# A change to a kernel

A Trainium2 kernel in raw Bass. Each change is traced through the code before it is run; then its result is given, and at the end why.

## The inputs

From the reference program:

~~~python
kernel_name = 'mk_xattn_ffn_d2_seqx_r2_418c9f'
~~~

The reference program's inputs, by name, type and shape:

~~~text
x: float32 [8, 100, 512]
ctx_1024: float32 [8, 722, 512]
L0_xattn_q_w: float32 [512, 512]
L0_xattn_q_b: float32 [512]
L0_xattn_k_w: float32 [512, 512]
L0_xattn_k_b: float32 [512]
L0_xattn_v_w: float32 [512, 512]
L0_xattn_v_b: float32 [512]
L0_xattn_o_w: float32 [512, 512]
L0_xattn_o_b: float32 [512]
L0_ffn_gamma: float32 [512]
L0_ffn_beta: float32 [512]
L0_ffn_Wg: float32 [8, 512]
L0_ffn_bg: float32 [8]
L0_ffn_W1: float32 [8, 2048, 512]
L0_ffn_b1: float32 [8, 2048]
L0_ffn_W2: float32 [8, 512, 2048]
L0_ffn_b2: float32 [8, 512]
L1_xattn_ln_g: float32 [512]
L1_xattn_ln_b: float32 [512]
L1_xattn_Wq: float32 [512, 1024]
L1_xattn_Wkv: float32 [512, 2048]
L1_xattn_Wm: float32 [512, 1024]
L1_xattn_Wo: float32 [1024, 512]
L1_xattn_bo: float32 [512]
L1_ffn_w_router: float32 [8, 512]
L1_ffn_w_gate: float32 [8, 1024, 512]
L1_ffn_w_up: float32 [8, 1024, 512]
L1_ffn_w_down: float32 [8, 512, 1024]
L1_ffn_ln_gamma: float32 [512]
L1_ffn_ln_beta: float32 [512]
~~~

## The kernel

This version passes the check below. Parts that the changes do not touch are left out, as marked.

~~~python
from contextlib import ExitStack
import numpy as np
import concourse.bass as bass
from concourse import mybir
F32 = mybir.dt.float32
F32R = mybir.dt.float32r
I32 = mybir.dt.int32
U32 = mybir.dt.uint32
ALU = mybir.AluOpType
ACT = mybir.ActivationFunctionType
AX = mybir.AxisListType.X
B, T, D, S = 8, 100, 512, 722
DC = D // 128
E = 8
CAP = 256
PASSES = (2 * B * T + E * (CAP - 1)) // CAP
# ... lines 17 to 26 left out
EPS = 1e-5
NEG = -1.0e30
class Steps:
    def __init__(self, eng, sem, first=0):
        self.eng, self.sem, self.first, self.n = eng, sem, first, 0
    def note(self, ins):
        self.n += 1
        return ins.then_inc(self.sem, 1)
    def settle(self):
        self.eng.wait_ge(self.sem, self.first + self.n)
    def link(self, ins):
        self.note(ins)
        self.settle()
class Core:
    def __init__(self, nc, ctx, a):
        self.nc, self.ctx, self.a, self.sems = nc, ctx, a, []
        self.ps = ctx.enter_context(nc.psum_tensor("banks", [128, 8, 512], F32))
# ... lines 44 to 46 left out
        self.st = self.sb(ctx, "stats", [T, B, 6])
# ... lines 48 to 50 left out
        self.table = self.sb(ctx, "table", [1, 16], I32)
        self.rows = nc.dram_tensor("slot_rows", ((PASSES + 1) * CAP, D), F32, kind="Internal").ap()
        self.outs = nc.dram_tensor("slot_outs", (PASSES * CAP, D), F32, kind="Internal").ap()
    def sb(self, ctx, name, shape, dt=F32):
        return ctx.enter_context(self.nc.sbuf_tensor(name, shape, dt))
    def sem(self, name):
        self.sems.append(self.nc.alloc_semaphore(name=name))
        return self.sems[-1]
# ... lines 59 to 64 left out
def aggregate(k, own, st, mv, rs, var_ready, some=range(B)):
# ... lines 66 to 69 left out
    part = slice(some[0], some[-1] + 1)
    nc.vector.tensor_scalar(rs[:, part], mv[:, part, 1], EPS, None, ALU.add).then_inc(var_ready, 1)
def root(k, pool, rs, var_ready, rstd_ready, turn):
    pool.wait_ge(var_ready, turn)
    pool.tensor_tensor(rs, rs, k.nhalf[:, 0:rs.shape[1]], ALU.pow).then_inc(rstd_ready, 1)
def double_norm(k, dve, own, mv, rs, rs2, var_ready, rstd_ready):
# ... lines 76 to 78 left out
    nc.vector.tensor_scalar(rs2[:], rs2[:], EPS, None, ALU.add).then_inc(var_ready, 1)
# ... lines 80 to 83 left out
def attention_0(k):
    nc, a, ps = k.nc, k.a, k.ps
    with ExitStack() as c:
# ... lines 87 to 92 left out
        ctxT = [k.sb(c, f"a0_ctx{u}", [128, DC, T]) for u in range(2)]
# ... lines 94 to 98 left out
        P = [k.sb(c, f"a0_P{u}", [T, H0, T]) for u in range(2)]
        PT = [k.sb(c, f"a0_PT{u}", [T, H0, T]) for u in range(2)]
        yT = [k.sb(c, f"a0_yT{u}", [128, DC, T]) for u in range(2)]
        st = k.sb(c, "a0_st", [T, B, 6])
        mv = k.sb(c, "a0_mv", [T, B, 2])
        rs = k.sb(c, "a0_rs", [T, B])
        own_s, va, ri = k.sem("a0_stats_own"), k.sem("a0_variance"), k.sem("a0_rstd")
# ... lines 106 to 114 left out
        ctx_in = [k.sem(f"a0_ctx_in{u}") for u in range(2)]
# ... lines 116 to 121 left out
        own_v, own_a = k.sem("a0_dve_own"), k.sem("a0_act_own")
# ... lines 123 to 134 left out
        with nc.Block() as block:
            @block.sync
            def _(sp):
# ... lines 138 to 141 left out
                def load(b, u):
                    sp.wait_ge(m["v"], done_before(b))
                    src = a["ctxT"][bass.ds(b, 1)].rearrange("b (c p) s -> p (b c) s", p=128)
                    sp.dma_start(ctxT[u][:], src[:, :, 0:T]).then_inc(ctx_in[u], 16)
# ... lines 146 to 159 left out
            def _(pool):
# ... lines 161 to 178 left out
                pool.wait_ge(zeroed, 16 * (2 * PASSES + 1))
            @block.tensor
            def _(pe):
                for n in "t q kk v s y o".split():
                    pe.sem_inc(m[n], AHEAD)
                pe.wait_ge(made, 5)
                def turn(b, u, first=False):
                    pe.wait_ge(m["xn"], done(b))
                    if not first:
                        pe.wait_ge(pts, 4 * b - 3)
                    for cc in range(DC):
                        mm = nc.tensor.transpose(ps[:, 6, T * cc:T * cc + T],
                                                 xn[u][:, 128 * cc:128 * cc + 128], k.ident[0:T, 0:T])
                    mm.then_inc(m["t"], 1)
                def projections(b, u, first=False):
# ... lines 194 to 204 left out
                    pe.wait_ge(ctx_in[u], 8 * (b - u) + 16)
# ... lines 206 to 281 left out
            def _(dve):
                for n in "xn xT qs ks vs nm p os".split():
                    dve.sem_inc(m[n], AHEAD)
# ... lines 285 to 292 left out
                def normalise_rows(b, u):
                    dve.wait_ge(m["t"], done_before(b))
                    nc.vector.tensor_scalar(xn[u][:], at(k.x, b), at(mv, b)[:, 0:1], rs[:, bass.ds(b, 1)],
                                            ALU.subtract, ALU.mult).then_inc(m["xn"], 1)
# ... lines 297 to 300 left out
                def queries(b, u):
                    dve.wait_ge(m["q"], done(b))
                    nc.vector.tensor_tensor(qT[u][:], ps[:, 7, 0:DC * T].rearrange("p (c t) -> p c t", c=DC),
                                            bc(qb[:], T), ALU.add).then_inc(m["qs"], 1)
                def keys(b, u):
                    dve.wait_ge(m["kk"], done(b))
                    for r in range(4):
                        q = slice(32 * r, 32 * r + 32)
                        ins = nc.vector.tensor_tensor(kD[u][q, :, r, :],
                                                      ps[q, 4, 0:DC * T].rearrange("p (c t) -> p c t", c=DC),
                                                      bc(kb[q, :], T), ALU.add)
                    ins.then_inc(m["ks"], 1)
                def values(b, u):
                    dve.wait_ge(m["v"], done(b))
                    nc.vector.tensor_tensor(v[u][:], ps[0:T, 5, :], vb[:], ALU.add).then_inc(m["vs"], 1)
# ... lines 316 to 325 left out
                def normalise(b, u, own):
                    dve.wait_ge(m["e"], done(b))
                    own.link(nc.vector.reciprocal(rinv[:], sums[u][:]))
                    nc.vector.tensor_tensor(P[u][:], P[u][:], bc(rinv[:], T), ALU.mult).then_inc(m["p"], 1)
                def add_output(b, own):
# ... lines 331 to 333 left out
                    nc.vector.tensor_tensor(xb, xb, ob[:], ALU.add).then_inc(m["os"], 1)
                    dve.wait_ge(m["os"], done(b))
                    nc.vector.bn_stats(at(k.st, b), xb)
                def head():
                    own = Steps(dve, own_v)
                    dve.wait_ge(ri, 1)
# ... lines 340 to 347 left out
                    dve.wait_ge(ri, 2)
# ... lines 349 to 370 left out
            def _(act):
                act.sem_inc(m["e"], AHEAD)
                act.sem_inc(m["ys"], AHEAD)
                act.sem_inc(pts, 2)
                def exponents(b, u):
                    act.wait_ge(m["nm"], done(b))
                    act.wait_ge(m["p"], done_before(b))
                    for h in range(H0):
                        ins = nc.scalar.activation(P[u][:, h, :], P[u][:, h, :], ACT.Exp, bias=nmax[u][:, h:h + 1],
                                                   scale=HD0 ** -0.5, accum_out=sums[u][:, h:h + 1])
                    ins.then_inc(m["e"], 1)
# ... lines 382 to 395 left out
def route(k, layer, rows):
    nc, a, ps = k.nc, k.a, k.ps
    L = f"r{layer}_"
    with ExitStack() as c:
# ... lines 400 to 404 left out
        mv = k.sb(c, L + "mv", [T, B, 2])
        rs = k.sb(c, L + "rs", [T, B])
# ... lines 407 to 415 left out
        before = k.sb(c, L + "before", [T, B + 1, E])
# ... lines 417 to 419 left out
        passno = k.sb(c, L + "passno", [1, PASSES + 1, E])
        tf = k.sb(c, L + "tf", [1, 16])
        w_in = k.sem(L + "w_in")
        made = k.sem(L + "const")
        norm = k.sem(L + "rows_ready")
        t_done, x_done = k.sem(L + "transposed"), [k.sem(f"{L}xT_ready{u}") for u in range(2)]
# ... lines 426 to 432 stand in the diff
            def _(sp):
                sp.dma_start(wg[:], a[f"Wg{layer}"].rearrange("(c p) e -> p c e", p=128)).then_inc(w_in, 16)
                if layer == 0:
# ... lines 436 to 439 left out
            def _(pool):
# ... lines 441 to 443 left out
                pool.iota(passno[:], pattern=[[1, PASSES + 1], [0, E]], base=0, channel_multiplier=0,
                          allow_small_or_imprecise_dtypes=True).then_inc(made, 1)
                pool.wait_ge(made, 3)
                pool.affine_select(out=upper[:], in_=ones[:], compare_op=ALU.is_gt, fill=0.0,
                                   base=0, pattern=[[1, T]], channel_multiplier=-1).then_inc(made, 1)
# ... lines 449 to 454 stand in the diff
                    pe.wait_ge(norm, b + 1)
                    if b >= 4:
                        pe.wait_ge(x_done[b % 2], b // 2 - 1)
# ... lines 458 to 467 left out
                mm.then_inc(lg, 1)
# ... lines 469 to 474 left out
            def _(dve):
                own = Steps(dve, own_v)
                aggregate(k, own, k.st, mv, rs, va)
                dve.wait_ge(ri, 1)
                if layer == 0:
                    double_norm(k, dve, own, mv, rs, rs2, va, ri)
# ... lines 481 to 483 left out
                for b in range(B):
                    nc.vector.tensor_scalar(rows[:, b, :], k.x[:, b, :], mv[:, b, 0:1], scale[:, b:b + 1],
                                            ALU.subtract, ALU.mult).then_inc(norm, 1)
                if layer == 0:
                    dve.wait_ge(w_in, 64)
                for b in range(1, B, 2):
                    dve.wait_ge(t_done, b + 1)
                    if layer == 0:
                        for cc in range(DC):
                            ins = nc.vector.tensor_scalar(xT[:, b, cc, :], ps[:, b % 4, T * cc:T * cc + T],
                                                          gam[:, cc:cc + 1], bet[:, cc:cc + 1], ALU.mult, ALU.add)
                    else:
                        ins = nc.vector.tensor_copy(xT[:, b].rearrange("p c t -> p (c t)"), ps[:, b % 4, 0:DC * T])
                    ins.then_inc(x_done[1], 1)
# ... lines 498 to 504 left out
                dve.wait_ge(lg, 1)
                dve.wait_ge(made, 4)
                logits = ps[0:T, 4, 0:B * E].rearrange("p (b e) -> p b e", e=E)
                if layer == 0:
                    own.link(nc.vector.tensor_tensor(pr[:], logits, bg[:].unsqueeze(1).broadcast_to([T, B, E]), ALU.add))
                    own.link(nc.vector.tensor_reduce(sm[:], pr[:], AX, ALU.max))
                    nc.vector.tensor_tensor(pr[:], pr[:], bc(sm[:], E), ALU.subtract).then_inc(ex, 1)
# ... lines 512 to 517 left out
                for j in range(2):
# ... lines 519 to 522 left out
                    own.link(nc.vector.tensor_tensor(k.oh[j][:], bc(sm[:], E),
                                                     rev[:].unsqueeze(1).broadcast_to([T, B, E]), ALU.is_equal))
                    if j == 0:
                        own.link(nc.vector.scalar_tensor_tensor(out=pr[:], in0=k.oh[0][:], scalar=-3.0e38, in1=pr[:],
                                                                op0=ALU.mult, op1=ALU.add))
                nc.vector.tensor_tensor(sel[:], k.oh[0][:], k.oh[1][:], ALU.add).then_inc(sel_r, 1)
                if layer == 0:
                    own.link(nc.vector.tensor_tensor(sm[:], m1[:, 0, :], m1[:, 1, :], ALU.add))
                    own.link(nc.vector.tensor_scalar(sm[:], sm[:], 1e-8, None, ALU.add))
                    own.link(nc.vector.reciprocal(sm[:], sm[:]))
                    for j in range(2):
                        own.note(nc.vector.tensor_tensor(k.wt[:, j, :], m1[:, j, :], sm[:], ALU.mult))
                else:
                    nc.vector.tensor_tensor(sm[:], m1[:, 1, :], m1[:, 0, :], ALU.subtract).then_inc(ex, 1)
                    dve.wait_ge(exd, 1)
                    own.link(nc.vector.tensor_scalar(rs[:], sm[:], 1.0, None, ALU.add))
                    own.link(nc.vector.reciprocal(k.wt[:, 0, :], rs[:]))
                    own.note(nc.vector.tensor_tensor(k.wt[:, 1, :], k.wt[:, 0, :], sm[:], ALU.mult))
                own.note(nc.vector.memset(before[:, 0, :], 0.0))
                own.note(nc.vector.memset(start[:, 0:1], 0.0))
                own.link(nc.vector.memset(npass[:], 0.0))
                dve.wait_ge(cnt, 1)
                for b in range(B):
                    own.link(nc.vector.tensor_tensor(before[:, b + 1, :], before[:, b, :], ps[0:T, 6, E * b:E * b + E],
                                                     ALU.add))
                for n in range(-(-B * T // CAP)):
                    own.link(nc.vector.scalar_tensor_tensor(out=npass[:], in0=before[:, B, :], scalar=float(n * CAP),
# ... lines 550 to 555 stand in the diff
                own.link(nc.vector.tensor_tensor(pr[:], pr[:], ps[0:T, 5, 0:B * E].rearrange("p (b e) -> p b e", e=E),
                                                 ALU.add))
                for j in range(2):
# ... lines 559 to 572 stand in the diff
                    act.wait_ge(w_in, 64)
                for b in range(0, B, 2):
                    act.wait_ge(t_done, b + 1)
                    if layer == 0:
                        for cc in range(DC):
                            ins = nc.scalar.activation(xT[:, b, cc, :], ps[:, b % 4, T * cc:T * cc + T], ACT.Identity,
                                                       bias=bet[:, cc:cc + 1], scale=gam[:, cc:cc + 1])
                    else:
                        ins = nc.scalar.copy(xT[:, b].rearrange("p c t -> p (c t)"), ps[:, b % 4, 0:DC * T])
                    ins.then_inc(x_done[0], 1)
# ... lines 583 to 587 left out
def experts(k, layer, rows_in, s1=None):
    nc, a, ps = k.nc, k.a, k.ps
    L = f"e{layer}_"
    gated = layer == 1
    FG = 2 if gated else 4
    NB = 4 * FG
# ... lines 594 to 600 left out
    with ExitStack() as c:
# ... lines 602 to 605 left out
        xf = k.sb(c, L + "xf", [128, DC, CAP])
# ... lines 607 to 619 left out
        t_done, xf_v, xf_a = k.sem(L + "transposed"), k.sem(L + "xf_dve"), k.sem(L + "xf_act")
# ... lines 621 to 631 left out
        with nc.Block() as block:
            @block.sync
            def _(sp):
# ... lines 635 to 660 left out
                if s1 is not None:
                    for n in range(s1.AHEAD):
                        sp.dma_start(s1.ahead(n), s1.chunk(a, n)).then_inc(ahead, 16)
                    sp.dma_start(s1.gam[:], a["ln_g"]).then_inc(ahead, 16)
                    sp.dma_start(s1.bet[:], a["ln_b"]).then_inc(ahead, 16)
                    sp.wait_ge(ahead, 64)
            @block.gpsimd
            def _(pool):
# ... lines 669 to 674 left out
                pool.sem_inc(y_free, 1)
                with pool.Fori(0, n) as j:
# ... lines 677 to 681 left out
                    pool.sem_inc(y_free, 1)
            @block.tensor
            def _(pe):
                n = pe.value_load(last, min_val=LEAST, max_val=PASSES)
                pe.sem_inc(t_done, 1)
                pe.sem_inc(up_done, USED)
                pe.sem_inc(out_done, USED)
                def turn(j):
                    pe.wait_ge(x_in, j * 16 + 16)
                    pe.wait_ge(xf_v, j + 1)
                    pe.wait_ge(xf_a, j + 1)
                    for s in range(2):
                        for cc in range(DC):
                            mm = nc.tensor.transpose(ps[:, 6 + s, 128 * cc:128 * cc + 128],
                                                     xs[:, s, 128 * cc:128 * cc + 128], k.ident[:])
                    mm.then_inc(t_done, 1)
# ... lines 698 to 734 left out
            def _(dve):
                n = dve.value_load(last, min_val=LEAST, max_val=PASSES)
                dve.sem_inc(xf_v, 1)
                dve.sem_inc(xl_done, 1)
                dve.sem_inc(lo_done, Q)
                dve.sem_inc(h_done, 4)
                dve.sem_inc(y_v, 1)
                if gated:
                    dve.sem_inc(f_done, 4)
# ... lines 744 to 750 left out
                def rows(j):
                    dve.wait_ge(t_done, j + 2)
                    dve.wait_ge(xl_done, j + 1)
                    if gated:
                        ins = nc.vector.tensor_copy(xf[:, :, 0:128], ps[:, 6, :].rearrange("p (c t) -> p c t", c=DC))
                    else:
                        for cc in range(DC):
                            ins = nc.vector.tensor_scalar(xf[:, cc, 0:128], ps[:, 6, 128 * cc:128 * cc + 128],
                                                          gam[:, cc:cc + 1], bet[:, cc:cc + 1], ALU.mult, ALU.add)
                    ins.then_inc(xf_v, 1)
                def rows_low(j):
                    dve.wait_ge(xh_done, j + 1)
                    nc.vector.tensor_tensor(xl[:], xf[:], xh[:].bitcast(F32), ALU.subtract).then_inc(xl_done, 1)
# ... lines 764 to 767 left out
                with dve.Fori(0, n) as j:
                    for kb in range(NB):
                        dve.wait_ge(out_done, NB * j + USED + kb - 3)
                        if gated:
                            dve.wait_ge(a_done, NB * j + kb + 1 + 2)
                            nc.vector.tensor_tensor(hf[kb % 4][:], gt[kb % 2][:], ps[:, 2 + kb % 2, 0:CAP],
                                                    ALU.mult).then_inc(f_done, 1)
# ... lines 775 to 777 left out
                        nc.vector.tensor_tensor(hl[kb % 4][:], hf[kb % 4][:], hh[kb % 4][:].bitcast(F32),
                                                ALU.subtract).then_inc(h_done, 1)
# ... lines 780 to 788 left out
            def _(act):
                n = act.value_load(last, min_val=LEAST, max_val=PASSES)
                act.sem_inc(xf_a, 1)
                act.sem_inc(y_a, 1)
                if gated:
                    act.sem_inc(a_done, 2)
                else:
                    act.sem_inc(f_done, 4)
                    act.wait_ge(c_in, 48)
                def high(j, g, i):
                    q = g * CH + i
                    act.wait_ge(w_in[q], j * 16 + 16)
                    act.wait_ge(out_done if i == OUT else up_done, NB * j + 4 * g + 4)
                    nc.scalar.copy(hi[g % 2][i][:], raw[q % RAW][:]).then_inc(hi_done, 1)
                def rows(j):
                    act.wait_ge(t_done, j + 2)
                    act.wait_ge(xl_done, j + 1)
                    if gated:
                        ins = nc.scalar.copy(xf[:, :, 128:256], ps[:, 7, :].rearrange("p (c t) -> p c t", c=DC))
                    else:
                        for cc in range(DC):
                            ins = nc.scalar.activation(xf[:, cc, 128:256], ps[:, 7, 128 * cc:128 * cc + 128],
                                                       ACT.Identity, bias=bet[:, cc:cc + 1], scale=gam[:, cc:cc + 1])
                    ins.then_inc(xf_a, 1)
                def rows_high(j):
                    act.wait_ge(xf_v, j + 2)
                    act.wait_ge(xf_a, j + 2)
                    act.wait_ge(up_done, NB * j + USED)
                    nc.scalar.copy(xh[:], xf[:]).then_inc(xh_done, 1)
                for i in range(CH):
                    high(0, 0, i)
                rows(0)
                rows_high(0)
                with act.Fori(0, n) as j:
                    e = 0 if gated else act.value_load(k.table[0:1, bass.ds(j, 1)], min_val=0, max_val=E - 1)
                    for kb in range(NB):
# ... lines 825 to 832 left out
                        for dj, g, i in next_chunks(kb):
                            high(j + dj, g, i)
                        if kb == NB - 3:
                            rows(j + 1)
                    rows_high(j + 1)
                    act.wait_ge(out_done, NB * j + USED + NB)
                    act.wait_ge(y_free, j + 1)
                    nc.scalar.copy(y[:, 1, :], ps[:, 5, :]).then_inc(y_a, 1)
# ... lines 841 to 846 stand in the diff
        dT = k.sb(c, L + "dT", [T + E, B, T])
        w8 = k.sb(c, L + "w8", [T, 2, B, E])
        lg = k.sb(c, L + "lg", [T, D])
        lb = k.sb(c, L + "lb", [T, D])
        z = k.sb(c, L + "z", [T, B, D])
        mv = k.sb(c, L + "mv", [T, B, 2])
        rs = k.sb(c, L + "rs", [T, B])
# ... lines 854 to 856 left out
        dr, added = k.sem(L + "diagonals"), k.sem(L + "added")
        own_v = k.sem(L + "dve_own")
        fin, stored = k.sem(L + "out_ready"), k.sem(L + "stored")
        va, ri = k.sem(L + "variance"), k.sem(L + "rstd")
        with nc.Block() as block:
            @block.sync
            def _(sp):
                if layer == 0:
                    sp.dma_start(y[T:T + E, 1], a["b2"].unsqueeze(1).broadcast_to([E, B, D])).then_inc(c_in, 16)
                else:
                    sp.dma_start(lg[:], a["gam1"].partition_broadcast(T)).then_inc(c_in, 16)
# ... lines 868 to 873 left out
            def _(pool):
                for b in range(B):
                    for j in range(2):
                        pool.indirect_dma_start(out=y[0:T, j, b, :], out_offset=None, in_=k.outs[:, :],
# ... lines 878 to 884 stand in the diff
                    for b in range(B):
                        pe.wait_ge(dr, b + 1)
                        mm = nc.tensor.transpose(ps[0:T + E, b // 4, T * (b % 4):T * (b % 4) + T], dg[:, 1, b, :],
                                                 k.ident[0:T, 0:T])
# ... lines 889 to 891 left out
                for b in range(B):
# ... lines 893 to 896 left out
                    nc.tensor.matmul(ps[0:T, b, :], *second, start=False, stop=True).then_inc(added, 1)
            @block.vector
            def _(dve):
                own = Steps(dve, own_v)
                if layer == 0:
                    for j in range(2):
                        own.note(nc.vector.tensor_tensor(w8[:, j], k.oh[j][:], bc(k.wt[:, j, :], E), ALU.mult))
                    own.settle()
                    own.link(nc.vector.tensor_tensor(dg[:, 1, :, T:T + E], w8[:, 0], w8[:, 1], ALU.add))
                for b in range(B):
                    for j in range(2):
                        ins = nc.vector.tensor_scalar(dg[:, j, b, 0:T], k.ident[0:T, 0:T], k.wt[:, j, b:b + 1], None,
                                                      ALU.mult)
                    ins.then_inc(dr, 1)
                if layer == 0:
                    dve.wait_ge(wt, 1)
                    for g in range(2):
                        ins = nc.vector.tensor_copy(dT[:, 4 * g:4 * g + 4, :].rearrange("p b t -> p (b t)"),
                                                    ps[0:T + E, g, 0:4 * T])
                    ins.then_inc(wc, 1)
                if layer == 0:
                    for b in range(B):
                        dve.wait_ge(added, b + 1)
                        own.link(nc.vector.tensor_tensor(k.x[:, b, :], k.x[:, b, :], ps[0:T, b, :], ALU.add))
                        nc.vector.bn_stats(k.st[:, b, :], k.x[:, b, :])
                else:
# ... lines 923 to 939 stand in the diff
    AHEAD = 2
    def __init__(self, k, ctx):
        nc = k.nc
        self.q = nc.dram_tensor("own_q", (2, B, 128, IC, T), F32, kind="Internal").ap()
        self.kk = nc.dram_tensor("own_k", (2, B, 128, IC, T), F32, kind="Internal").ap()
        self.v = nc.dram_tensor("own_v", (B, T, INNER), F32, kind="Internal").ap()
        self.wo = k.sb(ctx, "a1_wo", [128, IC, D])
        self.gam = k.sb(ctx, "a1_gam", [128, DC])
# ... lines 948 to 953 stand in the diff
    def chunk(a, n):
        w, first = [(a["Wq"], 0), (a["Wkv"], 0), (a["Wkv"], INNER), (a["Wm"], 0)][n // 2]
        first += 512 * (n % 2)
        return w[:, first:first + 512].rearrange("(c p) n -> p c n", p=128)
def project(k, s1):
    nc, a, ps = k.nc, k.a, k.ps
    N = 4 * T
    with ExitStack() as c:
        CHUNKS = 8
        later = [k.sb(c, f"p_raw{n}", [128, DC, 512]) for n in range(4)]
        raw = [s1.ahead(n) if n < s1.AHEAD else later[n % 4][:] for n in range(CHUNKS)]
# ... lines 965 to 967 left out
        xf = k.sb(c, "p_xf", [128, DC, B * T])
# ... lines 969 to 973 left out
        scale = (HD1 ** -0.5, 1.0)
        mv = k.sb(c, "p_mv", [T, B, 2])
        rs = k.sb(c, "p_rs", [T, B])
# ... lines 977 to 990 stand in the diff
            def _(sp):
                sp.sem_inc(st_free, 2)
                for n in range(s1.AHEAD, CHUNKS):
# ... lines 994 to 999 stand in the diff
                root(k, pool, rs2[:], va, ri, 2)
                for t, n in ((s1.q, 0), (s1.kk, 1)):
                    for i in range(2):
                        for half in range(2):
# ... lines 1004 to 1010 stand in the diff
                            pool.sem_inc(st_free, 1)
                for n in range(2):
                    for b in range(B):
                        u = b % 2
                        pool.wait_ge(v_st[u], 4 * n + b // 2 + 1)
                        pool.dma_start(s1.v[b][:, 512 * n:512 * n + 512], vst[u][:]).then_inc(v_out[u], 16)
                for u in range(2):
                    pool.wait_ge(v_out[u], 16 * B)
# ... lines 1019 to 1033 stand in the diff
                        for half in range(2):
                            if t == 0 and i == 0:
# ... lines 1036 to 1043 stand in the diff
                                for n, (w, x, cc) in enumerate(terms):
                                    mm = nc.tensor.matmul(ps[:, m, 0:N], w[:, cc, 128 * m:128 * m + 128],
# ... lines 1046 to 1051 stand in the diff
                        if n == 0 and b < 4:
                            pe.wait_ge(st_lo, 4 + 32 - 3 + b)
                        else:
                            pe.wait_ge(v_st[b % 2], 4 * n + b // 2 - 1)
                        terms = [(x, w, cc) for cc in range(DC)
                                 for x, w in ((xh, hi[n]), (xh, lo[n]), (xl, hi[n]))]
                        for q, (x, w, cc) in enumerate(terms):
# ... lines 1059 to 1070 left out
            def _(dve):
                own = Steps(dve, own_v)
                dve.sem_inc(st_lo, 4)
                aggregate(k, own, k.st, mv, rs, va)
                dve.wait_ge(ri, 1)
                double_norm(k, dve, own, mv, rs, rs2, va, ri)
                def low_of(n, dst, top):
                    dve.wait_ge(hi_done, n + 1)
                    nc.vector.tensor_tensor(dst, raw[n],
                                            top.bitcast(F32), ALU.subtract).then_inc(lo_done, 1)
                def rows_low(b):
                    dve.wait_ge(xh_r, b + 1)
                    nc.vector.tensor_tensor(xl[:, :, T * b:T * b + T], xf[:, :, T * b:T * b + T],
                                            xh[:, :, T * b:T * b + T].bitcast(F32), ALU.subtract).then_inc(xl_r, 1)
# ... lines 1085 to 1091 stand in the diff
                    if b >= 2:
                        dve.wait_ge(t_done, b - 1)
                    nc.vector.tensor_scalar(xn[b % 2][:], k.x[:, b, :], mv[:, b, 0:1], rs2[:, b:b + 1],
                                            ALU.subtract, ALU.mult).then_inc(xn_r, 1)
                    if b >= 1:
                        rows_scaled(b - 1)
                    if b >= 2:
                        rows_low(b - 2)
                    if b == 4:
                        low_of(0, lo[0][:], hi[0][:])
                rows_scaled(B - 1)
                rows_low(B - 2)
                rows_low(B - 1)
                for t in range(2):
                    for i in range(2):
                        for half in range(2):
                            for m in range(4):
                                job = 8 * i + 4 * half + m
                                dve.wait_ge(st_hi, 16 * t + job + 1)
                                nc.vector.scalar_tensor_tensor(
                                    out=stl[half][:, :, m, :], in0=ps[:, m, 0:N].rearrange("p (b t) -> p b t", t=T),
                                    scalar=scale[t], in1=sth[half][:, :, m, :].bitcast(F32),
                                    op0=ALU.mult, op1=ALU.subtract).then_inc(st_lo, 1)
                            if half == 0:
                                if i == 0:
                                    low_of(2 * t + 1, lo[1][:], hi[1][:])
                                else:
# ... lines 1119 to 1134 stand in the diff
                    act.wait_ge(xf_v, b + 1)
                    nc.scalar.copy(xh[:, :, T * b:T * b + T], xf[:, :, T * b:T * b + T]).then_inc(xh_r, 1)
                    if b == 0:
                        nc.scalar.copy(hi[0][:], raw[0]).then_inc(hi_done, 1)
                def high(n, dst):
                    if n >= s1.AHEAD:
                        act.wait_ge(w_in[n], 16)
                    nc.scalar.copy(dst, raw[n]).then_inc(hi_done, 1)
                for t in range(2):
                    for i in range(2):
                        for half in range(2):
                            act.wait_ge(st_free, 4 * t + 2 * i + half + 1)
                            for m in range(4):
                                job = 8 * i + 4 * half + m
                                act.wait_ge(pj, 16 * t + job + 8 + 1)
                                nc.scalar.activation(sth[half][:, :, m, :], ps[:, m, 0:N].rearrange("p (b t) -> p b t", t=T),
                                                     ACT.Identity, scale=scale[t]).then_inc(st_hi, 1)
                            if half == 0:
                                if i == 0:
                                    act.wait_ge(pj, 16 * t + 8)
                                    high(2 * t + 1, hi[1][:])
                                else:
                                    act.wait_ge(pj, 16 * t + 16)
                                    high(2 * t + 2, hi[0][:])
# ... lines 1159 to 1168 stand in the diff
def attend(k, s1):
    nc, a, ps = k.nc, k.a, k.ps
    NB = len(MB)
    NV = 2 * NB
    ORDER = [(0, 0), (1, 0), (0, 1), (1, 1)] + [(nb, g) for nb in range(2, NB) for g in range(2)]
    FINAL = [max(n for n in range(NV) if ORDER[n][0] == nb) for nb in range(NB)]
    MIDDLE = {0: 0, 1: 2, 2: 3, 3: 5, 4: 7, 5: 9, 6: 11}
    END = {0: 1, 2: 4, 3: 6, 4: 8, 5: 10}
    SPLIT = {0: (1, 2), 1: (1, 3), 2: (1, 4), 3: (1, 5), 6: (2, 0), 7: (2, 1)}
    WIDE = [(0, 512), (512, KEYS - 512)]
# ... lines 1179 to 1185 stand in the diff
        kT = [k.sb(c, f"a1_kT{u}", [128, 2, KEYS], F32R) for u in range(SLOTS)]
        v = [k.sb(c, f"a1_v{u}", [128, len(KB1), INNER]) for u in range(2)]
        P = [k.sb(c, f"a1_P{u}", [T, KEYS]) for u in range(4)]
        PT = [k.sb(c, f"a1_PT{u}", [128, len(KB1), T]) for u in range(4)]
# ... lines 1190 to 1195 left out
        craw_in = [k.sem(f"a1_craw_in{u}") for u in range(3)]
# ... lines 1197 to 1202 left out
        ri, pn, pt = k.sem("a1_rinv"), k.sem("a1_prob"), k.sem("a1_prob_turned")
# ... lines 1204 to 1206 left out
        od, os_, own_v = k.sem("a1_o"), k.sem("a1_added"), k.sem("a1_dve_own")
# ... lines 1208 to 1224 left out
        with nc.Block() as block:
            @block.sync
            def _(sp):
                def context(b, nb):
                    b, nb = b + nb // NB, nb % NB
                    if type(b) is int and b >= B:
                        return
                    first, size = MB[nb][0] - T, MB[nb][1]
                    after(sp, cl_done, NB * b + nb - 2)
                    src = a["ctxT"][bass.ds(b, 1)].rearrange("b (c p) s -> p (b c) s", p=128)
                    sp.dma_start(craw[nb % 3][:, :, 0:size], src[:, :, first:first + size])\
                        .then_inc(craw_in[nb % 3], 16)
                def own(b, m):
# ... lines 1238 to 1242 left out
                    for two in range(2):
                        r = slice(64 * two, 64 * two + 64)
                        sp.dma_start(qD[s][r, :, two, :].bitcast(F32),
                                     s1.q[:, bass.ds(b, 1), r, m, :].rearrange("n b p t -> p (n b) t"))\
                            .then_inc(qk_in[s], 16)
                    sp.dma_start(kT[s][:, :, 0:T].bitcast(F32),
                                 s1.kk[:, bass.ds(b, 1), :, m, :].rearrange("n b p t -> p (n b) t"))\
                        .then_inc(qk_in[s], 16)
                def own_values(b, u):
# ... lines 1252 to 1259 stand in the diff
                own_values(0, 0)
                own_values(1, 1)
                sp.dma_start(s1.wo[:], a["Wo"].rearrange("(c p) n -> p c n", p=128)).then_inc(o_in, 16)
                sp.dma_start(bo[:], a["bo"].partition_broadcast(T)).then_inc(o_in, 16)
                for nb in range(3, NB + 4):
                    context(0, nb)
                def step(b, u, m, left):
                    if left >= 0:
                        own(b, m + SLOTS - 1)
                    if m in SPLIT and left >= SPLIT[m][0]:
                        context(b + SPLIT[m][0], SPLIT[m][1] + 2)
# ... lines 1271 to 1278 left out
            def _(pe):
                def values(b, n, bank):
                    nb, g = ORDER[n]
                    size = MB[nb][1]
                    pe.wait_ge(cl_done, NB * b + nb + 1)
                    terms = [(x, w, cc) for cc in range(DC) for x, w in
                             ((ch[nb % 3], s1.wm[0]), (ch[nb % 3], s1.wm[1]), (cl[nb % 3], s1.wm[0]))]
# ... lines 1286 to 1316 left out
                def turn(p, m, two):
                    h = 2 * p + two
                    pe.wait_ge(pn, h + 1)
                    after(pe, pt_v, h)
                    after(pe, pt_a, h)
                    for n, (first, size) in enumerate(KB1):
                        mm = nc.tensor.transpose(ps[0:size, 4 + n // 5, T * (n % 5):T * (n % 5) + T],
                                                 P[(2 * m + two) % 4][:, first:first + size], k.ident[0:T, 0:T])
                    mm.then_inc(pt, 1)
# ... lines 1326 to 1386 left out
            def copy_values(eng, copy, done, b, u, n, bank):
                nb, g = ORDER[n]
                size = MB[nb][1]
                eng.wait_ge(val, NV * b + n + 1)
                copy(v[u][0:size, 1 + nb, 512 * g:512 * g + 512], ps[0:size, bank, :]).then_inc(done, 1)
# ... lines 1392 to 1399 left out
            def _(dve):
                dve.sem_inc(os_, 1)
                def split(b, nb):
                    b, nb = b + nb // NB, nb % NB
                    size = MB[nb][1]
                    dve.wait_ge(ch_done, NB * b + nb + 1)
                    nc.vector.tensor_tensor(cl[nb % 3][:, :, 0:size], craw[nb % 3][:, :, 0:size],
                                            ch[nb % 3][:, :, 0:size].bitcast(F32), ALU.subtract).then_inc(cl_done, 1)
# ... lines 1408 to 1410 left out
                def keys(p, m):
                    s = m % SLOTS
                    dve.wait_ge(th, p + 1)
                    nc.vector.tensor_tensor(kT[s][:, 1, T:KEYS], two_banks(4)[:, 0:S],
                                            kT[s][:, 0, T:KEYS].bitcast(F32), ALU.subtract).then_inc(tl, 1)
# ... lines 1416 to 1420 left out
                def normalise(p, m, two):
                    h = 2 * m + two
                    dve.wait_ge(ex, 2 * p + two + 1)
                    nc.vector.reciprocal(rinv[:, h:h + 1], sums[:, h:h + 1]).then_inc(ri, 1)
                    dve.wait_ge(ri, 2 * p + two + 1)
# ... lines 1426 to 1431 left out
                def step(b, u, m, left):
# ... lines 1433 to 1453 left out
                    if m == 1 and exists(p - 2):
                        xb = at(k.x, b - 1)
                        dve.wait_ge(od, b)
                        nc.vector.tensor_tensor(xb, xb, ps[0:T, 6, :], ALU.add).then_inc(own_v, 1)
                        dve.wait_ge(own_v, b)
                        nc.vector.tensor_tensor(xb, xb, bo[:], ALU.add).then_inc(os_, 1)
# ... lines 1460 to 1465 left out
            def _(act):
                act.sem_inc(ys, 2)
                def split(b, nb):
                    b, nb = b + nb // NB, nb % NB
                    size = MB[nb][1]
                    act.wait_ge(craw_in[nb % 3], 32 * b + 16 * (nb // 3) + 16)
                    pb, pn_ = (b, nb - 3) if nb >= 3 else (b - 1, nb + 3)
                    after(act, val, NV * pb + FINAL[pn_] + 1)
                    nc.scalar.copy(ch[nb % 3][:, :, 0:size], craw[nb % 3][:, :, 0:size]).then_inc(ch_done, 1)
# ... lines 1475 to 1514 left out
def build(nc, a):
    with ExitStack() as ctx:
        k = Core(nc, ctx, a)
        def routed(layer, s1=None):
# ... lines 1519 to 1526 left out
        with ExitStack() as shared:
            s1 = Attention1(k, shared)
# ... lines 1529 to 1570 left out
~~~

## The check

Each version is built for the chip and then run in the instruction-level simulator with its race detector on. The run must end, and the outputs must be finite and agree with the reference within bounds. A version can fail by a data race, a semaphore race, a deadlock, NaN or inf, wrong values, a read of memory that it has not written, or a refusal by the build. The simulator fills memory that was never written with NaN and refuses most reads of bytes that still belong to an earlier tile.

## Change 1, to the kernel above

~~~diff
--- before.py
+++ after.py
@@ -426,7 +426,7 @@
         lg = k.sem(L + "logits")
         ex, exd = k.sem(L + "exp_asked"), k.sem(L + "exp_done")
         sel_r, cnt = k.sem(L + "chosen"), k.sem(L + "counted")
-        own_v = k.sem(L + "dve_own")
+        own_v, own_p, started = k.sem(L + "dve_own"), k.sem(L + "pool_own"), k.sem(L + "first_passes")
         va, ri = k.sem(L + "variance"), k.sem(L + "rstd")
         with nc.Block() as block:
             @block.sync
@@ -449,6 +449,18 @@
                 root(k, pool, rs[:], va, ri, 1)
                 if layer == 0:
                     root(k, pool, rs2[:], va, ri, 2)
+                own = Steps(pool, own_p)
+                own.note(pool.memset(tf[:], 0.0))
+                pool.wait_ge(started, 1)
+                own.link(pool.tensor_tensor(passno[:], passno[:],
+                                            start[0:1, 1:E + 1].unsqueeze(1).broadcast_to([1, PASSES + 1, E]), ALU.is_ge))
+                for half in (4, 2, 1):
+                    own.link(pool.tensor_tensor(passno[:, :, 0:half], passno[:, :, 0:half],
+                                                passno[:, :, half:2 * half], ALU.add))
+                own.link(pool.tensor_copy(tf[:, 0:PASSES + 1], passno[:, :, 0]))
+                own.link(pool.tensor_scalar(tf[:], tf[:], float(E - 1), None, ALU.min))
+                own.link(pool.tensor_copy(tf[:, 15:16], start[0:1, E:E + 1]))
+                own.link(pool.tensor_copy(k.table[:], tf[:]))
             @block.tensor
             def _(pe):
                 for b in range(B):
@@ -550,6 +562,7 @@
                                                             in1=npass[:], op0=ALU.is_gt, op1=ALU.add))
                 for e in range(E):
                     own.link(nc.vector.tensor_tensor(start[:, e + 1:e + 2], start[:, e:e + 1], npass[:, e:e + 1], ALU.add))
+                dve.sem_inc(started, 1)
                 own.link(nc.vector.scalar_tensor_tensor(out=pr[:], in0=start[:, 0:E].unsqueeze(1).broadcast_to([T, B, E]),
                                                         scalar=float(CAP), in1=before[:, 0:B, :],
                                                         op0=ALU.mult, op1=ALU.add))
@@ -559,14 +572,6 @@
                     own.link(nc.vector.tensor_tensor(t1[:], pr[:], k.oh[j][:], ALU.mult))
                     own.link(nc.vector.tensor_reduce(slotf[:, j, :], t1[:], AX, ALU.add))
                 own.note(nc.vector.tensor_copy(k.slot[:], slotf[:]))
-                own.link(nc.vector.tensor_tensor(passno[:], passno[:],
-                                                 start[0:1, 1:E + 1].unsqueeze(1).broadcast_to([1, PASSES + 1, E]), ALU.is_ge))
-                own.note(nc.vector.memset(tf[:], 0.0))
-                own.settle()
-                own.link(nc.vector.tensor_reduce(tf[:, 0:PASSES + 1], passno[:], AX, ALU.add))
-                own.link(nc.vector.tensor_scalar(tf[:], tf[:], float(E - 1), None, ALU.min))
-                own.link(nc.vector.tensor_copy(tf[:, 15:16], start[0:1, E:E + 1]))
-                own.link(nc.vector.tensor_copy(k.table[:], tf[:]))
             @block.scalar
             def _(act):
                 if layer == 0:
@@ -841,6 +846,7 @@
 def combine(k, layer):
     nc, a, ps = k.nc, k.a, k.ps
     L = f"c{layer}_"
+    EARLY = B - 2
     with ExitStack() as c:
         y = k.sb(c, L + "y", [T + E, 2, B, D])
         dg = k.sb(c, L + "dg", [T, 2, B, T + E])
@@ -878,7 +884,8 @@
                                                 in_offset=bass.IndirectOffsetOnAxis(ap=k.slot[:, j, b:b + 1], axis=0))\
                             .then_inc(y_in[b], 16)
                 if layer == 1:
-                    root(k, pool, rs[:], va, ri, 1)
+                    root(k, pool, rs[:, 0:EARLY], va, ri, 1)
+                    root(k, pool, rs[:, EARLY:B], va, ri, 2)
             @block.tensor
             def _(pe):
                 if layer == 0:
@@ -923,17 +930,18 @@
                     dve.wait_ge(c_in, 32)
                     for b in range(B):
                         own.note(nc.vector.tensor_tensor(k.x[:, b, :], k.x[:, b, :], lb[:], ALU.add))
+                    for n, part in enumerate((slice(0, EARLY), slice(EARLY, B))):
+                        for b in range(B)[part]:
+                            dve.wait_ge(added, b + 1)
+                            own.link(nc.vector.bn_stats(k.st[:, b, :], ps[0:T, b, :]))
+                            own.link(nc.vector.bn_aggr(mv[:, b, :], k.st[:, b, :]))
+                            own.note(nc.vector.scalar_tensor_tensor(out=z[:, b, :], in0=ps[0:T, b, :],
+                                                                    scalar=mv[:, b, 0:1], in1=lg[:],
+                                                                    op0=ALU.subtract, op1=ALU.mult))
+                        own.settle()
+                        nc.vector.tensor_scalar(rs[:, part], mv[:, part, 1], EPS, None, ALU.add).then_inc(va, 1)
                     for b in range(B):
-                        dve.wait_ge(added, b + 1)
-                        own.link(nc.vector.bn_stats(k.st[:, b, :], ps[0:T, b, :]))
-                        own.link(nc.vector.bn_aggr(mv[:, b, :], k.st[:, b, :]))
-                        own.note(nc.vector.scalar_tensor_tensor(out=z[:, b, :], in0=ps[0:T, b, :],
-                                                                scalar=mv[:, b, 0:1], in1=lg[:],
-                                                                op0=ALU.subtract, op1=ALU.mult))
-                    own.settle()
-                    nc.vector.tensor_scalar(rs[:], mv[:, :, 1], EPS, None, ALU.add).then_inc(va, 1)
-                    dve.wait_ge(ri, 1)
-                    for b in range(B):
+                        dve.wait_ge(ri, 1 if b < EARLY else 2)
                         nc.vector.scalar_tensor_tensor(out=k.x[:, b, :], in0=z[:, b, :], scalar=rs[:, b:b + 1],
                                                        in1=k.x[:, b, :], op0=ALU.mult, op1=ALU.add).then_inc(fin, 1)
 class Attention1:
@@ -948,6 +956,7 @@
         self.bet = k.sb(ctx, "a1_bet", [128, DC])
     def context_weights(self, k, ctx):
         self.wm = [k.sb(ctx, f"a1_wm{n}", [128, DC, INNER], F32R) for n in range(2)]
+        self.craw = [k.sb(ctx, f"a1_craw{u}", [128, DC, 128]) for u in range(3)]
     def ahead(self, n):
         return self.wo[:, 4 * n:4 * n + 4, :]
     @staticmethod
@@ -977,14 +986,16 @@
         rs2 = k.sb(c, "p_rs2", [T, B])
         va, ri, own_v = k.sem("p_variance"), k.sem("p_rstd"), k.sem("p_dve_own")
         xn_r, t_done = k.sem("p_xn_ready"), k.sem("p_transposed")
-        xf_v = k.sem("p_xf_dve")
+        xf_v, ctx_in = k.sem("p_xf_dve"), k.sem("p_ctx_in")
         xf_r, xh_r, xl_r = k.sem("p_xf"), k.sem("p_xh"), k.sem("p_xl")
         w_in = [k.sem(f"p_w_in{n}") for n in range(8)]
         hi_done, lo_done = k.sem("p_hi_done"), k.sem("p_lo_done")
         pj, st_hi, st_lo = k.sem("p_projected"), k.sem("p_staged_hi"), k.sem("p_staged_lo")
         st_out, st_free = k.sem("p_stored"), k.sem("p_stage_free")
         v_st, v_out = [k.sem(f"p_v_staged{u}") for u in range(2)], [k.sem(f"p_v_stored{u}") for u in range(2)]
-        def out_of(t, pair, g, i, half):
+        def row_bank(b, cc):
+            return 4 + 2 * (b % 2) + cc // 2
+        def out_of(t, pair, i, half):
             return t[pair, 4 * half:4 * half + 4, :, 4 * i:4 * i + 4, :].rearrange("b p m t -> p b (m t)")
         with nc.Block() as block:
             @block.sync
@@ -994,6 +1005,10 @@
                     if n >= s1.AHEAD + 4:
                         sp.wait_ge(lo_done, n - 3)
                     sp.dma_start(raw[n], s1.chunk(a, n)).then_inc(w_in[n], 16)
+                for nb in range(3):
+                    sp.dma_start(s1.craw[nb][:], a["ctxT"][0].rearrange("(c p) s -> p c s", p=128)
+                                 [:, :, 128 * nb:128 * nb + 128]).then_inc(ctx_in, 16)
+                sp.wait_ge(ctx_in, 48)
             @block.gpsimd
             def _(pool):
                 root(k, pool, rs[:], va, ri, 1)
@@ -1004,7 +1019,7 @@
                             g = 4 * n + 2 * i + half
                             pool.wait_ge(st_lo, 4 * g + 4 + 4)
                             for pair, tile in ((0, sth), (1, stl)):
-                                pool.dma_start(out_of(t, pair, g, i, half),
+                                pool.dma_start(out_of(t, pair, i, half),
                                                tile[half][:].bitcast(F32).rearrange("p b m t -> p b (m t)"))\
                                     .then_inc(st_out, 16)
                             pool.wait_ge(st_out, 32 * (g + 1))
@@ -1019,15 +1034,17 @@
             @block.tensor
             def _(pe):
                 pe.sem_inc(pj, 8)
-                for b in range(B):
+                def turn(b):
                     pe.wait_ge(xn_r, b + 1)
-                    if b >= 4:
-                        pe.wait_ge(xf_r, b - 3)
-                        pe.wait_ge(xf_v, b - 3)
+                    if b >= 2:
+                        pe.wait_ge(xf_r, b - 1)
+                        pe.wait_ge(xf_v, b - 1)
                     for cc in range(DC):
-                        mm = nc.tensor.transpose(ps[:, 4 * (cc // 2) + b % 4, T * cc:T * cc + T],
+                        mm = nc.tensor.transpose(ps[:, row_bank(b, cc), T * cc:T * cc + T],
                                                  xn[b % 2][:, 128 * cc:128 * cc + 128], k.ident[0:T, 0:T])
                     mm.then_inc(t_done, 1)
+                for b in range(4):
+                    turn(b)
                 for t in range(2):
                     for i in range(2):
                         pe.wait_ge(lo_done, 2 * t + i + 1)
@@ -1036,8 +1053,6 @@
                                 pe.wait_ge(xl_r, 4 * half + 4)
                             for m in range(4):
                                 job = 8 * i + 4 * half + m
-                                if t == 0 and job < 4:
-                                    pe.wait_ge(xf_r, 4 + m + 1)
                                 pe.wait_ge(st_lo, 16 * t + job + 1)
                                 terms = [(w, x, cc) for cc in range(DC)
                                          for w, x in ((hi[i], xh), (hi[i], xl), (lo[i], xh))]
@@ -1046,6 +1061,8 @@
                                                           x[:, cc, N * half:N * half + N],
                                                           start=n == 0, stop=n == len(terms) - 1)
                                 mm.then_inc(pj, 1)
+                                if t == 0 and job < 4:
+                                    turn(4 + job)
                 for n in range(2):
                     pe.wait_ge(lo_done, 4 + n + 1)
                     for b in range(B):
@@ -1085,7 +1102,7 @@
                 def rows_scaled(b):
                     dve.wait_ge(t_done, b + 1)
                     for cc in range(DC // 2, DC):
-                        ins = nc.vector.tensor_scalar(xf[:, cc, T * b:T * b + T], ps[:, 4 + b % 4, T * cc:T * cc + T],
+                        ins = nc.vector.tensor_scalar(xf[:, cc, T * b:T * b + T], ps[:, row_bank(b, cc), T * cc:T * cc + T],
                                                       s1.gam[:, cc:cc + 1], s1.bet[:, cc:cc + 1], ALU.mult, ALU.add)
                     ins.then_inc(xf_v, 1)
                 for b in range(B):
@@ -1119,16 +1136,16 @@
                                     low_of(2 * t + 2, lo[0][:], hi[0][:])
                 run = staged_v(dve, nc.vector.tensor_copy, 1)
                 low_of(5, lo[1][:], hi[1][:])
+                low_of(6, s1.wm[1][:, :, 0:512], s1.wm[0][:, :, 0:512])
                 run(0)
-                low_of(6, s1.wm[1][:, :, 0:512], s1.wm[0][:, :, 0:512])
+                low_of(7, s1.wm[1][:, :, 512:1024], s1.wm[0][:, :, 512:1024])
                 run(1)
-                low_of(7, s1.wm[1][:, :, 512:1024], s1.wm[0][:, :, 512:1024])
             @block.scalar
             def _(act):
                 for b in range(B):
                     act.wait_ge(t_done, b + 1)
                     for cc in range(DC // 2):
-                        ins = nc.scalar.activation(xf[:, cc, T * b:T * b + T], ps[:, b % 4, T * cc:T * cc + T],
+                        ins = nc.scalar.activation(xf[:, cc, T * b:T * b + T], ps[:, row_bank(b, cc), T * cc:T * cc + T],
                                                    ACT.Identity, bias=s1.bet[:, cc:cc + 1], scale=s1.gam[:, cc:cc + 1])
                     ins.then_inc(xf_r, 1)
                     act.wait_ge(xf_r, b + 1)
@@ -1159,10 +1176,10 @@
                 run = staged_v(act, nc.scalar.copy, 0)
                 act.wait_ge(pj, 8 + 32)
                 high(5, hi[1][:])
+                high(6, s1.wm[0][:, :, 0:512])
                 run(0)
-                high(6, s1.wm[0][:, :, 0:512])
+                high(7, s1.wm[0][:, :, 512:1024])
                 run(1)
-                high(7, s1.wm[0][:, :, 512:1024])
 def after(eng, sem, n):
     if type(n) is not int or n > 0:
         eng.wait_ge(sem, n)
@@ -1179,7 +1196,7 @@
     SLOTS = 4
     assert KEYS - 512 >= 256 and len(MIDDLE) + len(END) == NV
     with ExitStack() as c:
-        craw = [k.sb(c, f"a1_craw{u}", [128, DC, 128]) for u in range(3)]
+        craw = s1.craw
         ch = [k.sb(c, f"a1_ch{u}", [128, DC, 128], F32R) for u in range(3)]
         cl = [k.sb(c, f"a1_cl{u}", [128, DC, 128], F32R) for u in range(3)]
         qD = [k.sb(c, f"a1_qD{u}", [128, 2, 2, T], F32R) for u in range(SLOTS)]
@@ -1252,8 +1269,8 @@
                     after(sp, yd, IC * (b - 1))
                     sp.dma_start(v[u][0:T, 0, :], s1.v[bass.ds(b, 1)].rearrange("b t n -> t (b n)"))\
                         .then_inc(v_in[u], 16)
-                for nb in range(3):
-                    context(0, nb)
+                for u in range(3):
+                    sp.sem_inc(craw_in[u], 16)
                 sp.wait_ge(made, SLOTS)
                 for m in range(SLOTS - 1):
                     own(0, m)
~~~

### Trace

1. The diff, in order.
 - `route`: new semaphores `own_p`, `started`. The pass-table chain over `passno`, `tf`, `start`, `k.table` moves from DVE to Pool; DVE adds `dve.sem_inc(started, 1)`.
 - `combine`: `EARLY = B - 2` = 6. Layer 1's variance and root are split into columns 0:6 and 6:8 of `rs`, with `va` and `ri` reaching 2.
 - `Attention1.context_weights`: allocates `self.craw`, three [128, 4, 128] fp32 tiles. `attend` uses them in place of its own.
 - `project`, names: `ctx_in`, `row_bank`, and `out_of` without `g`.
 - `project`, sync: three loads into `s1.craw`, then a wait for 48.
 - `project`, PE: `turn(b)`, four turns before the projections and turns 4 to 7 after jobs 0 to 3. Banks go from 0-7 to 4-7, and the wait on `xf_r` per job is removed.
 - `project`, DVE and ACT: reads through `row_bank`; `low_of(6)`, `low_of(7)`, `high(6)`, `high(7)` move ahead of the `run` calls.
 - `attend`, sync: three `sp.sem_inc(craw_in[u], 16)` replace three `context(0, nb)` loads.

2. Route on Pool. Does Pool read `start` before DVE has written it? The last write is `own.link(... start[:, e + 1:e + 2] ...)`, whose `settle` blocks the DVE sequencer before `dve.sem_inc(started, 1)`. Pool then waits for `started` >= 1, so the order holds.
 `passno` comes from the iota, and `pool.wait_ge(made, 3)` stands before the affine_select. PASSES = (1600 + 2040) // 256 = 14, so 15 columns of 8 are compared. The halvings add 0:4 with 4:8, 0:2 with 2:4, and 0:1 with 1:2; each output only overlays its own first input, and each is linked. The result is the sum over 8 in `passno[:, :, 0]`. The memset of `tf` is counted in `own`, so the first link settles it. All operands are in SBUF, and the Trainium skill (GPSIMD Engine Reference) forbids Pool only PSUM.

3. The final DVE write in `route` is now `own.note(nc.vector.tensor_copy(k.slot[:], slotf[:]))` with no settle. Could `combine` read `k.slot` early? Its users are in later Blocks. Layer 0's `combine` ends DVE with an uncounted `bn_stats` into `k.st`, which `project` aggregates in the next Block, so the Block end carries such a completion. The last `slotf` reduction is linked. No fault here.

4. Combine. The first trip has b = 0..5, `own.settle()`, `rs[:, 0:6]`, `va` = 1; Pool raises six columns using `nhalf[:, 0:6]`, `ri` = 1. The second has b = 6, 7, `rs[:, 6:8]`, `va` = 2, `ri` = 2. Is column 6 ever read at `ri` = 1? `dve.wait_ge(ri, 1 if b < EARLY else 2)` gives 2 for b = 6 and 7. `z` and the `lb` additions are settled before.

5. Space during `project`. Growth is 3 x 2048 = 6144 bytes per partition. Named buffers: `later` 32768, `wo` 16384, `wm` 32768, `craw` 6144, `xf`/`xh`/`xl` 38400, `xn` 4096, `hi`/`lo` 32768, `sth`/`stl` 25600, `vst` 4096, `k.x` 16384. That makes 209408. Small tiles (`ident`, `st`, `oh`, `wt` and so on) add about 1600, giving about 211008 against about 208 KiB. It fits by this count, although some declarations are left out.

6. The PE order in `project`. The new code issues `turn(0)` to `turn(3)`. For b = 2, `pe.wait_ge(xf_r, 1)` and `pe.wait_ge(xf_v, 1)` protect banks 4 and 5, last read for row 0. For b = 3, the value is 2, for banks 6 and 7. Bank reuse is therefore guarded. After turn 3, `t_done` is 4.
 PE then waits for `lo_done` >= 1, and for half 0 it meets `pe.wait_ge(xl_r, 4 * half + 4)`, which is `xl_r` >= 4. Only after job 0 does `turn(4 + job)` issue turn 4 and bring `t_done` to 5.

7. Can DVE bring `xl_r` to 4 with `t_done` held at 4? The DVE loop does, per b: `dve.wait_ge(t_done, b - 1)` when b >= 2, the `xn` write, `rows_scaled(b - 1)`, then `rows_low(b - 2)`.
 - b = 1: `rows_scaled(0)` needs `t_done` >= 1; met.
 - b = 2: `rows_scaled(1)` needs 2; `rows_low(0)` gives `xl_r` = 1.
 - b = 3: `rows_scaled(2)` needs 3; `rows_low(1)` gives 2.
 - b = 4: `rows_scaled(3)` needs 4; `rows_low(2)` gives 3. `low_of(0, ...)` gives `lo_done` = 1.
 - b = 5: the opening wait is `t_done` >= 4, met, and `xn_r` becomes 6. Then `rows_scaled(4)` runs `dve.wait_ge(t_done, b + 1)` with b = 4, needing 5.
 `rows_low(3)`, the fourth `xl_r` increment, stands behind that wait in the same stream. DVE stops with `xl_r` = 3.

8. Does anything else raise either semaphore? `t_done` is raised only by `mm.then_inc(t_done, 1)` in `turn`, and PE's head gives credit only to `pj`. `xl_r` is raised only in `rows_low`; DVE's head gives credit only to `st_lo`. A credit on `t_done` would also break the meaning of `rows_scaled`'s b + 1. ACT cannot help: for b = 4 it waits for `t_done` >= 5 too. The wait's guard is cut by the print, but `4 * half + 4` has to apply at t = 0, i = 0, half = 0, where `xh` and `xl` of rows 0 to 3 are first read.
 The old version issued all eight turns before the projections, so `t_done` reached 5 without `xl_r`. The new cycle is PE job 0 -> `xl_r` 4 -> DVE `rows_scaled(4)` -> `t_done` 5 -> `turn(4)` -> PE job 0.

9. Remaining places. In `attend`, the `sem_inc` puts 16 in each `craw_in`; the nb = 3 load follows `cl_done` >= 1, hence after ACT's wait for 16, so counts are ordered. The Trainium skill (DMA: Bandwidth & Descriptors) wants a DMA semaphore to be 0 at its first DMA use, and here it would be 16. This lies after the stopped block. The offsets 128 * nb must match `MB`, which is left out; six blocks for 722 with 128-wide tiles agree with them.
 The moved `high(6)` and `high(7)` keep the order 5, 6, 7 on ACT, matching `low_of`.

10. Weighing: the route, combine and space suspicions close. The cycle in `project` holds on every schedule, because it rests only on program order within PE and DVE and on single-source counts. It is met before `attend` starts. The forecast is a hang, with PE at `xl_r` >= 4 and DVE and ACT at `t_done` >= 5.

Verdict before the run: it deadlocks (chance of passing: 2 in 100).

### Result

The version was refused by the build.

~~~text
AssertionError: tensor_tensor on nc.gpsimd: is_ge with in0 dt.float32, in1 dt.float32 and out dt.float32 has no Pool-engine datapath: with a floating-point out the Pool engine runs only pow, or add, subtract and mult on floating-point inputs (neuron-cc: NCC_IBIR766 "the Pool engine only supports pow/add/subtract/mult for float TensorTensor", or NCC_IXCG966 / NCC_IXCG083 when in0 is a 32- or 64-bit integer); use nc.vector.tensor_tensor
  line 1546, in build: routed(0, s1)
  line 1538, in routed: route(k, layer, rows)
  line 439, in route: @block.gpsimd
  line 455, in _: own.link(pool.tensor_tensor(passno[:], passno[:],
~~~

## Trying a fix

The message names a `tensor_tensor` on `nc.gpsimd` with `is_ge` and float32 on all sides; a float Pool `tensor_tensor` has only pow, add, subtract and mult. Its line 455 is the comparison of `passno` with `start` that the change moved out of the DVE stream. The three halving adds and `root`'s pow use listed operators. This repair compares elsewhere and orders the result before Pool's adds. DVE already holds `start` and has waited for `made` >= 4, so one linked comparison before `dve.sem_inc(started, 1)` suffices; the rest of the chain stays on Pool. The build stopped in `route`, before `project`, where step 7's cycle stands: DVE's `rows_scaled(4)` needs `t_done` 5 ahead of `rows_low(3)`. Putting `rows_low(b - 2)` first breaks that cycle.

~~~diff
--- before.py
+++ after.py
@@ -453,6 +453,4 @@
                 own.note(pool.memset(tf[:], 0.0))
                 pool.wait_ge(started, 1)
-                own.link(pool.tensor_tensor(passno[:], passno[:],
-                                            start[0:1, 1:E + 1].unsqueeze(1).broadcast_to([1, PASSES + 1, E]), ALU.is_ge))
                 for half in (4, 2, 1):
                     own.link(pool.tensor_tensor(passno[:, :, 0:half], passno[:, :, 0:half],
@@ -563,4 +561,6 @@
                 for e in range(E):
                     own.link(nc.vector.tensor_tensor(start[:, e + 1:e + 2], start[:, e:e + 1], npass[:, e:e + 1], ALU.add))
+                own.link(nc.vector.tensor_tensor(passno[:], passno[:],
+                                                 start[0:1, 1:E + 1].unsqueeze(1).broadcast_to([1, PASSES + 1, E]), ALU.is_ge))
                 dve.sem_inc(started, 1)
                 own.link(nc.vector.scalar_tensor_tensor(out=pr[:], in0=start[:, 0:E].unsqueeze(1).broadcast_to([T, B, E]),
@@ -1111,8 +1111,8 @@
                     nc.vector.tensor_scalar(xn[b % 2][:], k.x[:, b, :], mv[:, b, 0:1], rs2[:, b:b + 1],
                                             ALU.subtract, ALU.mult).then_inc(xn_r, 1)
+                    if b >= 2:
+                        rows_low(b - 2)
                     if b >= 1:
                         rows_scaled(b - 1)
-                    if b >= 2:
-                        rows_low(b - 2)
                     if b == 4:
                         low_of(0, lo[0][:], hi[0][:])
~~~

The comparison settles before `started` rises, so Pool reads finished flags. In `project`, at b = 5 `rows_low(3)` needs only `xh_r` 4, which follows from `t_done` 4 and `rows_scaled(3)` at b = 4. `xl_r` reaches 4, job 0 runs and turn 4 follows; turns 5 to 7 find their counts too. Remaining risks are the Pool `tensor_scalar` with `min`, the 6144 extra bytes, and `craw_in` starting at 16. A pass is likelier than not. Chance of passing: 77 in 100.

The patched version passed the check.

The run confirms that the build accepts the remaining Pool chain and that `project` ends with right values; the patched version was not run on a chip. The patch cures the refusal by giving up one comparison's move to Pool. No run tested the `rows_low` swap alone; it makes DVE wait for ACT's `xh_r` before `rows_scaled`. Issuing `turn(4)` before job 0 would be another place to break the cycle.

## Why change 1 failed

The message itself gives the deciding rule: which operations a float `tensor_tensor` may use depends on the engine that runs it. In the passing kernel the comparison stood on `nc.vector`, and moving the chain carried the operation along.

The second fault follows from program order: an in-order stream cannot supply a count that stands behind a wait for that count's own consumer. The old PE stream protected `project` by issuing all eight turns before the projections.

On a chip. The build refuses this version, so no program exists and nothing reaches a chip.

The trace in hindsight. Step 2 went wrong. It traced the order of `start` and `started`, then closed the operands with "All operands are in SBUF, and the Trainium skill (GPSIMD Engine Reference) forbids Pool only PSUM." It checked memory and never whether Pool can execute `ALU.is_ge`. The diff shows the same call leaving `nc.vector` for `pool` with fp32 tiles, while the only Pool `tensor_tensor` printed in the passing kernel is `ALU.pow` in `root`.

Step 10 ranked the cycle of steps 7 and 8 first, but a build refusal precedes any execution. The cycle holds on recount, yet no run reached it in the failing version, so its hang is shown by the code alone. The patched version does not have it. Step 8 also went wrong in a detail: it says that the guard of the wait on `xl_r` is cut by the print. The kernel prints it, `if t == 0 and i == 0:`, directly above the hunk that opens with that wait. It admits t = 0, i = 0, half = 0, so the cycle stands on printed lines.

Step 9's semaphore preset remains in the patched version; its simulator pass settles nothing about the chip.

To carry over. When a change moves an elementwise instruction from DVE to Pool, check the ALU operation and the dtypes against what Pool accepts for that instruction, as well as where the operands live. Settle such build rules before ranking any hang found in the schedule, and mend that hang too, since a refusal can hide it.
